# A change to a kernel

A Trainium2 kernel in Tile for eight cores. Each change is traced through the code before it is run; then its result is given, and at the end why.

## The inputs

From the reference program:

~~~python
kernel_name = 'mk_adj_resnorm_d4_adj_r2_918bee'
~~~

The reference program's inputs, by name, type and shape, before any split over the cores:

~~~text
x: bfloat16 [32, 256, 128]
adj: bfloat16 [32, 256, 256]
L0_gnn_W_t: bfloat16 [128, 128]
L0_gnn_b_t: bfloat16 [128]
L0_gnn_W_h: bfloat16 [128, 128]
L0_gnn_theta: bfloat16 [128, 128]
L1_gnn_eps: bfloat16 [1]
L1_gnn_W1: bfloat16 [128, 256]
L1_gnn_b1: bfloat16 [256]
L1_gnn_W2: bfloat16 [256, 128]
L1_gnn_b2: bfloat16 [128]
L2_gnn_w_se: bfloat16 [3, 128]
L2_gnn_b_se: bfloat16 [3]
L2_gnn_conv1_w: bfloat16 [128, 128, 1]
L2_gnn_bn1_g: bfloat16 [128]
L2_gnn_bn1_b: bfloat16 [128]
L2_gnn_bn1_m: bfloat16 [128]
L2_gnn_bn1_v: bfloat16 [128]
L2_gnn_conv2_w: bfloat16 [128, 128, 17]
L2_gnn_bn2_g: bfloat16 [128]
L2_gnn_bn2_b: bfloat16 [128]
L2_gnn_bn2_m: bfloat16 [128]
L2_gnn_bn2_v: bfloat16 [128]
L2_gnn_w_msg: bfloat16 [128, 128]
L2_gnn_b_msg: bfloat16 [128]
L2_gnn_w_ih: bfloat16 [384, 256]
L2_gnn_b_ih: bfloat16 [384]
L2_gnn_w_hh: bfloat16 [384, 128]
L2_gnn_b_hh: bfloat16 [384]
L3_gnn_W_q: bfloat16 [128, 128]
L3_gnn_W_k: bfloat16 [128, 128]
L3_gnn_W_v: bfloat16 [128, 128]
L3_gnn_W_e: bfloat16 [8, 1]
L3_gnn_W_o: bfloat16 [128, 128]
~~~

## The kernel

This version passes the check below.

~~~python
import ml_dtypes
import numpy as np
from concourse import bass, mybir
BF = mybir.dt.bfloat16
F32 = mybir.dt.float32
ACT = mybir.ActivationFunctionType
ALU = mybir.AluOpType
AX = mybir.AxisListType
NBAT = 4
NB = 1
NG = NBAT // NB
W = NB * 256
NBLK = NB * 2
NEG = -1.0e30
def input_shard_spec():
    c = ("core_a", "core_b", "hbm")
    return {"x": (c, None, None), "adj": (c, None, None)}
def _consts():
    bf = ml_dtypes.bfloat16
    eye = np.eye(128, dtype=np.float32)
    C = eye - 1.0 / 128
    J = np.full((128, 128), 1.0 / 128, np.float32)
    I3 = 3.0 * eye
    I2 = np.zeros((128, 2, 64), np.float32)
    for k in range(128):
        I2[k, :, k % 64] = 1.0
    pm = np.zeros((128, 2), np.float32)
    for k in range(128):
        pm[k, (k // 16) % 2] = 1.0
    big = np.concatenate([eye, C, J, I3, I2.reshape(128, 128), pm], axis=1)
    return big.astype(bf)
def kernel(tc, ins, outs):
    nc = tc.nc
    out = outs[0]
    from contextlib import ExitStack
    es = ExitStack()
    with es:
        const = es.enter_context(tc.tile_pool(name="const", bufs=1))
        wk = es.enter_context(tc.tile_pool(name="wk", bufs=4))
        ps = es.enter_context(tc.tile_pool(name="ps", bufs=8, space=bass.MemoryType.PSUM))
        def ct(shape, dt, name):
            return const.tile(shape, dt, name=name, tag=name)
        def psum(name="p", dt=F32):
            n = 512 if dt == F32 else 1024
            return ps.tile([128, n], dt, name=name, tag="p")
        mm = nc.tensor.matmul
        cst = ct([128, 642], BF, "cst")
        cdram = nc.inline_tensor(_consts(), name="cst_table")
        x_sb = ct([128, NBAT, 2, 128], BF, "x_sb")
        adj_sb = ct([128, NBAT, 512], BF, "adj_sb")
        xr = ins["x"][:, :, :].rearrange("b (p q) d -> p b q d", q=2)
        ar = ins["adj"][:, :, :].rearrange("b (p q) m -> p b (q m)", q=2)
        w_h = ct([128, 128], BF, "w_h")
        w_t = ct([128, 128], BF, "w_t")
        theta = ct([128, 128], BF, "theta")
        btc = ct([128, 1], BF, "btc")
        ld = nc.sync.dma_start
        ldA = nc.scalar.dma_start
        ld(out=adj_sb[:, 0:1], in_=ar[:, 0:1])
        ldA(out=cst[:], in_=cdram[:])
        ldA(out=x_sb[:, 0:2], in_=xr[:, 0:2])
        ld(out=w_t[:], in_=ins["L0_gnn_W_t"][:, :])
        ldA(out=theta[:], in_=ins["L0_gnn_theta"][:, :])
        ld(out=adj_sb[:, 1:2], in_=ar[:, 1:2])
        ldA(out=w_h[:], in_=ins["L0_gnn_W_h"][:, :])
        ld(out=x_sb[:, 2:4], in_=xr[:, 2:4])
        ld(out=adj_sb[:, 2:4], in_=ar[:, 2:4])
        nc.gpsimd.dma_start(out=btc[:], in_=ins["L0_gnn_b_t"][:].rearrange("(d o) -> d o", o=1))
        VR = {}
        rows = ct([32, 128], BF, "rows")
        nc.vector.memset(rows[:], 0.0)
        order = [
            ("L1_gnn_b1", 2), ("L1_gnn_b2", 1),
            ("L2_gnn_bn1_g", 1), ("L2_gnn_bn1_b", 1), ("L2_gnn_bn1_m", 1), ("L2_gnn_bn1_v", 1),
            ("L2_gnn_bn2_g", 1), ("L2_gnn_bn2_b", 1), ("L2_gnn_bn2_m", 1), ("L2_gnn_bn2_v", 1),
            ("L2_gnn_b_ih", 3), ("L2_gnn_b_hh", 3),
        ]
        r = 0
        vec_dmas = []
        for nme, k in order:
            VR[nme] = r
            vec_dmas.append((rows[r:r + k, :], ins[nme][:].rearrange("(k d) -> k d", d=128)))
            r += k
        VR["w_se"] = r
        vec_dmas.append((rows[r:r + 3, :], ins["L2_gnn_w_se"][:, :]))
        w1 = ct([128, 256], BF, "w1")
        w2 = ct([128, 2, 128], BF, "w2")
        eps_b = ct([128, 1], BF, "eps_b")
        c1w = ct([128, 128], BF, "c1w")
        c2w = ct([128, 128, 17], BF, "c2w")
        wmsg = ct([128, 128], BF, "wmsg")
        wih = ct([128, 3, 256], BF, "wih")
        whh = ct([128, 3, 128], BF, "whh")
        wq = ct([128, 128], BF, "wq")
        wkk = ct([128, 128], BF, "wkk")
        wv = ct([128, 128], BF, "wv")
        wo = ct([128, 128], BF, "wo")
        we = ct([128, 8], BF, "we")
        bmsg = ct([128, 128], BF, "bmsg")
        nc.vector.memset(bmsg[:], 0.0)
        ld(out=w1[:], in_=ins["L1_gnn_W1"][:, :])
        ld(out=w2[:], in_=ins["L1_gnn_W2"][:, :].rearrange("(k p) d -> p k d", p=128))
        ld(out=c1w[:], in_=ins["L2_gnn_conv1_w"][:, :, :].rearrange("o i k -> o (i k)"))
        nc.gpsimd.dma_start(out=c2w[:], in_=ins["L2_gnn_conv2_w"][:, :, :])
        for i, (o_, i_) in enumerate(vec_dmas):
            ld(out=o_, in_=i_)
            if i == 2:
                ld(out=eps_b[:], in_=ins["L1_gnn_eps"][:].rearrange("(o k) -> o k", o=1).broadcast_to([128, 1]))
        nc.gpsimd.dma_start(out=wih[:], in_=ins["L2_gnn_w_ih"][:, :].rearrange("(k p) d -> p k d", p=128))
        nc.gpsimd.dma_start(out=whh[:], in_=ins["L2_gnn_w_hh"][:, :].rearrange("(k p) d -> p k d", p=128))
        nc.gpsimd.dma_start(out=wmsg[:], in_=ins["L2_gnn_w_msg"][:, :])
        ld(out=wq[:], in_=ins["L3_gnn_W_q"][:, :])
        ld(out=wkk[:], in_=ins["L3_gnn_W_k"][:, :])
        ld(out=wv[:], in_=ins["L3_gnn_W_v"][:, :])
        ld(out=wo[:], in_=ins["L3_gnn_W_o"][:, :])
        ld(out=we[:], in_=ins["L3_gnn_W_e"][:, :].rearrange("h o -> o h").broadcast_to([128, 8]))
        ld(out=bmsg[0:1, :], in_=ins["L2_gnn_b_msg"][:].rearrange("(o d) -> o d", o=1))
        ident = cst[:, 0:128]
        Cc = cst[:, 128:256]
        Jm = cst[:, 256:384]
        I3 = cst[:, 384:512]
        I2 = cst[:, 512:640]
        pmb = cst[:, 640:642]
        ones = ct([128, 128], BF, "ones")
        nc.vector.memset(ones[:], 1.0)
        h1p = ct([128, NBAT, 272], BF, "h1p")
        nc.vector.memset(h1p[:, :, 0:8], 0.0)
        nc.vector.memset(h1p[:, :, 264:272], 0.0)
        BDv = ct([128, NBAT, 4, 4, 34], BF, "BDv")
        U = ct([128, NBAT * 2, 64], BF, "U")
        def fills(b):
            if b == 0:
                nc.gpsimd.memset(U[:], 0.0)
                nc.gpsimd.memset(U[:, :, 11:13], 1.0)
                nc.gpsimd.memset(U[:, :, 41:43], 1.0)
            nc.gpsimd.memset(BDv[:, b], 0.0)
            nc.gpsimd.memset(BDv[0:64, b, :, :, 16:17], 1.0)
            nc.gpsimd.memset(BDv[64:128, b, :, :, 33:34], 1.0)
        pm = ct([128, 2], F32, "pm")
        nc.vector.tensor_copy(out=pm[:], in_=pmb)
        adjT = ct([128, NBAT, 2, 256], BF, "adjT")
        mskT = ct([128, NBAT, 2, 256], BF, "mskT")
        AM = ct([128, NBAT, 2, 2, 256], BF, "AM")
        xT = ct([128, NBAT * 256], BF, "xT")
        mhalf = ct([128, NBAT * 2], F32, "mhalf")
        nc.vector.memset(mhalf[:], -0.5)
        def rsq(dst, src, eps):
            n = dst.shape[1]
            t = wk.tile([128, n], F32, name="rq", tag="rq")
            nc.vector.tensor_scalar(out=t[:], in0=src, scalar1=eps, scalar2=None, op0=ALU.add)
            nc.gpsimd.tensor_tensor(out=dst, in0=t[:], in1=mhalf[:, 0:n], op=ALU.pow)
        degn = ct([128, NBAT * 2], F32, "degn")
        normn = ct([128, NBAT * 2], F32, "normn")
        xs = ct([128, NBAT * 2, 128], BF, "xs")
        def prep(g):
            b0 = g * NB
            nc.vector.tensor_reduce(
                out=degn[:, b0 * 2:b0 * 2 + NBLK],
                in_=adj_sb[:, b0:b0 + NB].rearrange("p b (q m) -> p (b q) m", q=2),
                axis=AX.X, op=ALU.add)
            rsq(normn[:, b0 * 2:b0 * 2 + NBLK], degn[:, b0 * 2:b0 * 2 + NBLK], 1e-6)
            for k in range(NBLK):
                kk = b0 * 2 + k
                nc.vector.tensor_scalar(
                    out=xs[:, kk, :], in0=x_sb[:, b0 + k // 2, k % 2, :],
                    scalar1=normn[:, kk:kk + 1], scalar2=None, op0=ALU.mult)
            for b in range(b0, b0 + NB):
                tp = psum("adjt", BF)
                for qm in range(2):
                    for qn in range(2):
                        o = (qm * 2 + qn) * 128
                        nc.tensor.transpose(
                            tp[:, o:o + 128],
                            adj_sb[:, b, qn * 256:(qn + 1) * 256].rearrange("p (m q) -> p q m", q=2)[:, qm, :],
                            ident)
                nc.vector.tensor_copy(out=adjT[:, b].rearrange("p q n -> p (q n)"), in_=tp[:, 0:512])
            tp = psum("xt", BF)
            for k in range(NBLK):
                nc.tensor.transpose(tp[:, k * 128:(k + 1) * 128], x_sb[:, b0 + k // 2, k % 2, :], ident)
            nc.scalar.copy(out=xT[:, b0 * 256:b0 * 256 + W], in_=tp[:, 0:W])
        def prep_mask():
            nc.vector.tensor_scalar(
                out=mskT[:], in0=adjT[:], scalar1=0.0, scalar2=NEG, op0=ALU.is_equal, op1=ALU.mult)
            for h in range(2):
                nc.sync.dma_start(out=AM[0:64, :, :, h, :], in_=adjT[h * 64:(h + 1) * 64])
                nc.sync.dma_start(out=AM[64:128, :, :, h, :], in_=mskT[h * 64:(h + 1) * 64])
        cols = ct([128, 32], F32, "cols")
        hb = ct([128, 8], F32, "hb")
        w_hn = ct([128, 128], BF, "w_hn")
        w2c = ct([128, 2, 128], BF, "w2c")
        I1 = ct([128, 128], BF, "I1")
        b2c = ct([128, 1], F32, "b2c")
        def prep_w0():
            nc.vector.tensor_scalar(out=hb[:, 0:1], in0=btc[:], scalar1=0.5, scalar2=None, op0=ALU.mult)
            nc.vector.tensor_scalar(out=w_hn[:], in0=w_h[:], scalar1=-1.0, scalar2=None, op0=ALU.mult)
        def col(nme, k=0):
            c = VR[nme] + k
            return cols[:, c:c + 1]
        def prep_w1():
            tp = psum("vt", BF)
            nc.tensor.transpose(tp[:, 0:32], rows[:], ident[0:32, 0:32])
            nc.vector.tensor_copy(out=cols[:], in_=tp[:, 0:32])
            sm = wk.tile([128, 2], F32, name="sm", tag="sm")
            nc.vector.tensor_reduce(out=sm[:], in_=w2[:], axis=AX.X, op=ALU.add)
            nc.vector.tensor_scalar(out=sm[:], in0=sm[:], scalar1=1.0 / 128, scalar2=None, op0=ALU.mult)
            for k in range(2):
                nc.vector.tensor_scalar(out=w2c[:, k, :], in0=w2[:, k, :], scalar1=sm[:, k:k + 1], scalar2=None, op0=ALU.subtract)
            e1 = wk.tile([128, 1], F32, name="e1", tag="e1")
            nc.vector.tensor_scalar(out=e1[:], in0=eps_b[:], scalar1=1.0, scalar2=None, op0=ALU.add)
            nc.vector.tensor_scalar(out=I1[:], in0=ident, scalar1=e1[:], scalar2=None, op0=ALU.mult)
            b2b = wk.tile([128, 1], BF, name="b2b", tag="b2b")
            nc.vector.tensor_copy(out=b2b[:], in_=col("L1_gnn_b2"))
            p = psum("b2")
            mm(p[:, 0:1], Cc, b2b[:], start=True, stop=True)
            nc.vector.tensor_copy(out=b2c[:], in_=p[:, 0:1])
        bnv = ct([128, 4], F32, "bnv")
        c1s = ct([128, 128], BF, "c1s")
        c1T = ct([128, 128], BF, "c1T")
        c2T = ct([128, 17, 128], BF, "c2T")
        wmT = ct([128, 128], BF, "wmT")
        wiT = ct([128, 2, 3, 128], BF, "wiT")
        whT = ct([128, 3, 128], BF, "whT")
        seT = ct([128, 3], BF, "seT")
        gb = ct([128, 4], F32, "gb")
        def prep_w2a():
            for i in (1, 2):
                o = (i - 1) * 2
                g_, b_, m_, v_ = (col("L2_gnn_bn%d_%s" % (i, z)) for z in "gbmv")
                rs = wk.tile([128, 1], F32, name="rs", tag="rs")
                rsq(rs[:], v_, 1e-5)
                nc.vector.tensor_tensor(out=bnv[:, o:o + 1], in0=rs[:], in1=g_, op=ALU.mult)
                t = wk.tile([128, 1], F32, name="rt", tag="rt")
                nc.vector.tensor_tensor(out=t[:], in0=m_, in1=bnv[:, o:o + 1], op=ALU.mult)
                nc.vector.tensor_tensor(out=bnv[:, o + 1:o + 2], in0=b_, in1=t[:], op=ALU.subtract)
            nc.vector.tensor_scalar(out=c1s[:], in0=c1w[:], scalar1=bnv[:, 0:1], scalar2=None, op0=ALU.mult)
            nc.vector.tensor_copy(out=seT[:], in_=cols[:, VR["w_se"]:VR["w_se"] + 3])
            bi, bh = VR["L2_gnn_b_ih"], VR["L2_gnn_b_hh"]
            t = wk.tile([128, 2], F32, name="gt", tag="gt")
            nc.vector.tensor_tensor(out=t[:], in0=cols[:, bi:bi + 2], in1=cols[:, bh:bh + 2], op=ALU.add)
            nc.vector.tensor_scalar(out=gb[:, 0:2], in0=t[:], scalar1=0.5, scalar2=None, op0=ALU.mult)
            nc.vector.tensor_copy(out=gb[:, 2:3], in_=cols[:, bi + 2:bi + 3])
            nc.vector.tensor_scalar(out=gb[:, 3:4], in0=cols[:, bh + 2:bh + 3], scalar1=0.5, scalar2=None, op0=ALU.mult)
        def tr_into(srcs, dst_flat, scale=None, eng=None):
            n = len(srcs)
            for s in range(0, n, 8):
                m = min(8, n - s)
                tp = psum("wt", BF)
                for k in range(m):
                    nc.tensor.transpose(tp[:, k * 128:(k + 1) * 128], srcs[s + k], ident)
                dst = dst_flat[:, s * 128:(s + m) * 128]
                if scale is not None:
                    nc.vector.tensor_scalar(out=dst, in0=tp[:, 0:m * 128], scalar1=scale, scalar2=None, op0=ALU.mult)
                else:
                    (eng or nc.vector.tensor_copy)(out=dst, in_=tp[:, 0:m * 128])
        def prep_w2b():
            tr_into([c1w_s[:] for c1w_s in (c1s,)], c1T[:])
            tr_into([wmsg[:]], wmT[:])
            c2f = c2T[:].rearrange("i t o -> i (t o)")
            for lo in range(0, 17, 4):
                hi = min(17, lo + 4)
                tr_into([c2w[:, :, t] for t in range(lo, hi)], c2f[:, lo * 128:hi * 128])
                yield
            for c in range(2):
                tr_into([wih[:, g, c * 128:(c + 1) * 128] for g in range(3)],
                        wiT[:, c].rearrange("i g o -> i (g o)"))
                yield
            tr_into([whh[:, g, :] for g in range(2)], whT[:, 0:2].rearrange("i g o -> i (g o)"))
            tr_into([whh[:, 2, :]], whT[:, 2], scale=0.5)
            yield
        wqT = ct([128, 128], BF, "wqT")
        wkT = ct([128, 128], BF, "wkT")
        wvT = ct([128, 128], BF, "wvT")
        woT = ct([128, 128], BF, "woT")
        WB = ct([128, 4, 128], BF, "WB")
        def prep_w3():
            tr_into([wq[:]], wqT[:], scale=0.25)
            tr_into([wkk[:]], wkT[:])
            tr_into([wv[:]], wvT[:])
            p = psum("wo")
            mm(p[:, 0:128], wo[:], Cc, start=True, stop=True)
            nc.vector.tensor_copy(out=woT[:], in_=p[:, 0:128])
            nc.vector.tensor_tensor(
                out=WB[0:64].rearrange("k g (a j) -> k g a j", a=2),
                in0=I2[0:64].rearrange("k (a j) -> k a j", a=2).unsqueeze(1).broadcast_to([64, 4, 2, 64]),
                in1=we[0:64].rearrange("k (g a) -> k g a", a=2).unsqueeze(3).broadcast_to([64, 4, 2, 64]),
                op=ALU.mult)
            nc.vector.tensor_copy(out=WB[64:128], in_=I2[64:128].unsqueeze(1).broadcast_to([64, 4, 128]))
        def bslice(g):
            return range(g * NB, (g + 1) * NB)
        def lnN(c_ps, dst, nm):
            ss = wk.tile([128, NBLK], F32, name="ss" + nm, tag="ss")
            junk = wk.tile([128, 128], BF, name="jk" + nm, tag="jk")
            for k in range(NBLK):
                nc.scalar.activation(out=junk[:], in_=c_ps[:, k * 128:(k + 1) * 128], func=ACT.Square,
                                     scale=float(128 ** -0.5), accum_out=ss[:, k:k + 1])
            rs = wk.tile([128, NBLK], F32, name="rsn" + nm, tag="rsn")
            rsq(rs[:], ss[:], 1e-5)
            nc.vector.tensor_tensor(
                out=dst, in0=c_ps[:, 0:W].rearrange("p (k d) -> p k d", d=128),
                in1=rs[:].unsqueeze(2).broadcast_to([128, NBLK, 128]), op=ALU.mult)
        st = {}
        def wt(shape, dt, nm):
            return wk.tile(shape, dt, name=nm, tag=nm)
        def rowscale(rs, nm):
            dg = wt([128, NBLK, 128], BF, "dg")
            for k in range(NBLK):
                nc.gpsimd.tensor_scalar(out=dg[:, k, :], in0=ident, scalar1=rs[:, k:k + 1], scalar2=None, op0=ALU.mult)
            rb = psum("rb")
            mm(rb[:, 0:W], ones[:], dg[:].rearrange("p k n -> p (k n)"), start=True, stop=True)
            return rb
        def L0(g):
            b0 = g * NB
            gs = slice(b0 * 256, b0 * 256 + W)
            nrm = wt([128, W], F32, "nrm")
            nbp = rowscale(normn[:, b0 * 2:b0 * 2 + NBLK], "n")
            nc.scalar.copy(out=nrm[:], in_=nbp[:, 0:W])
            ap_ = psum("agg")
            for i, b in enumerate(bslice(g)):
                for q in range(2):
                    mm(ap_[:, i * 256:(i + 1) * 256], xs[:, b * 2 + q, :], adjT[:, b, q, :], start=q == 0, stop=q == 1)
            hs = wt([128, W], BF, "hs")
            nc.vector.tensor_tensor(out=hs[:], in0=ap_[:, 0:W], in1=nrm[:], op=ALU.mult)
            yield
            lg = psum("lg")
            mm(lg[:, 0:W], w_t[:], xT[:, gs], start=True, stop=True)
            t = wt([128, W], BF, "t0")
            nc.scalar.activation(out=t[:], in_=lg[:, 0:W], func=ACT.Tanh, scale=0.5, bias=hb[:, 0:1])
            gt = wt([128, W], BF, "g0")
            nc.vector.tensor_scalar(out=gt[:], in0=t[:], scalar1=0.5, scalar2=0.5, op0=ALU.mult, op1=ALU.add)
            yield
            het = psum("het")
            mm(het[:, 0:W], w_h[:], xT[:, gs], start=True, stop=True)
            Q = psum("Q")
            mm(Q[:, 0:W], w_hn[:], xT[:, gs], start=True, stop=False)
            mm(Q[:, 0:W], theta[:], hs[:], start=False, stop=True)
            yield
            u = wt([128, W], BF, "u0")
            nc.vector.tensor_tensor(out=u[:], in0=Q[:, 0:W], in1=gt[:], op=ALU.mult)
            o = wt([128, W], BF, "o0")
            nc.vector.tensor_tensor(out=o[:], in0=het[:, 0:W], in1=u[:], op=ALU.add)
            rl = wt([128, W], BF, "rl")
            nc.scalar.activation(out=rl[:], in_=o[:], func=ACT.Relu, scale=-1.0)
            ex = wt([128, W], BF, "ex")
            nc.scalar.activation(out=ex[:], in_=rl[:], func=ACT.Exp, scale=-1.0)
            xo = wt([128, W], BF, "xo")
            nc.gpsimd.tensor_tensor(out=xo[:], in0=xT[:, gs], in1=o[:], op=ALU.add)
            yield
            c = psum("c0")
            for k in range(NBLK):
                s = slice(k * 128, (k + 1) * 128)
                for j, tt in enumerate((xo, rl, ex)):
                    mm(c[:, s], tt[:, s], Cc, start=j == 0, stop=j == 2)
            x1 = wt([128, NBLK, 128], BF, "x1")
            yield
            lnN(c, x1[:], "0")
            st["x1", g] = x1
            yield
        def lnT(c, x_out, bias, eps, nm):
            sq = wt([128, W], BF, "sq")
            nc.scalar.activation(out=sq[:], in_=c[:, 0:W], func=ACT.Square, bias=bias if bias is not None else 0.0)
            csb = wt([128, W], BF, "csb")
            if bias is None:
                nc.scalar.copy(out=csb[:], in_=c[:, 0:W])
            else:
                nc.scalar.activation(out=csb[:], in_=c[:, 0:W], func=ACT.Identity, bias=bias)
            yield
            vp = psum("var")
            for k in range(NBLK):
                mm(vp[:, k:k + 1], sq[:, k * 128:(k + 1) * 128], Jm[:, 0:1], start=True, stop=True)
            rs = wt([128, NBLK], F32, "rsT")
            rsq(rs[:], vp[:, 0:NBLK], eps)
            yield
            rb = rowscale(rs, nm)
            nc.vector.tensor_tensor(out=x_out, in0=rb[:, 0:W], in1=csb[:], op=ALU.mult)
        def L1(g):
            x1 = st["x1", g]
            hp = psum("h1")
            first = True
            for i, b in enumerate(bslice(g)):
                cs = slice(i * 256, (i + 1) * 256)
                mm(hp[:, cs], x1[:, i * 2, :], adjT[:, b, 0, :], start=first, stop=False, skip_group_check=True)
                first = False
                mm(hp[:, cs], x1[:, i * 2 + 1, :], adjT[:, b, 1, :], start=False, stop=False, skip_group_check=True)
                for q in range(2):
                    k = i * 2 + q
                    mm(hp[:, k * 128:(k + 1) * 128], x1[:, k, :], I1[:], start=False, stop=True, skip_group_check=True)
            hT = wt([128, W], BF, "hT")
            nc.vector.tensor_copy(out=hT[:], in_=hp[:, 0:W])
            yield
            uT = wt([128, 2, W], BF, "uT")
            for k in range(2):
                up = psum("u1")
                mm(up[:, 0:W], w1[:, k * 128:(k + 1) * 128], hT[:], start=True, stop=True)
                if k == 0:
                    nc.scalar.activation(out=uT[:, k, :], in_=up[:, 0:W], func=ACT.Relu, bias=col("L1_gnn_b1", k))
                else:
                    nc.vector.tensor_scalar(out=uT[:, k, :], in0=up[:, 0:W], scalar1=col("L1_gnn_b1", k), scalar2=0.0,
                                            op0=ALU.add, op1=ALU.max)
            yield
            c = psum("c1")
            mm(c[:, 0:W], w2c[:, 0, :], uT[:, 0, :], start=True, stop=False, skip_group_check=True)
            mm(c[:, 0:W], w2c[:, 1, :], uT[:, 1, :], start=False, stop=False, skip_group_check=True)
            for k in range(NBLK):
                mm(c[:, k * 128:(k + 1) * 128], x1[:, k, :], ident, start=False, stop=True, skip_group_check=True)
            x2 = wt([128, W], BF, "x2T")
            yield from lnT(c, x2[:], b2c[:], 1e-5, "1")
            st["x2", g] = x2
            yield
        def L2(g):
            b0 = g * NB
            x2 = st["x2", g]
            p = psum("cv1")
            mm(p[:, 0:W], c1T[:], x2[:], start=True, stop=True)
            nc.scalar.activation(
                out=h1p[:, b0:b0 + NB, 8:264].rearrange("c b (p q) -> c b q p", q=2),
                in_=p[:, 0:W].rearrange("c (b q p) -> c b q p", b=NB, q=2),
                func=ACT.Relu, bias=bnv[:, 1:2])
            k0 = b0 * 2
            sp = psum("s")
            for k in range(NBLK):
                mm(sp[:, k * 3:k * 3 + 3], x2[:, k * 128:(k + 1) * 128], seT[:], start=True, stop=True)
            yield
            S = wt([128, NBLK, 3], F32, "S")
            nc.vector.tensor_copy(out=S[:], in_=sp[:, 0:NBLK * 3].rearrange("p (k c) -> p k c", c=3))
            Ug = U[:, k0:k0 + NBLK, :]
            nc.vector.tensor_copy(
                out=Ug[:, :, 32:44].rearrange("p k (r c) -> p k r c", c=6)[:, :, :, 0:3],
                in_=S[:].unsqueeze(2).broadcast_to([128, NBLK, 2, 3]))
            nc.vector.tensor_tensor(out=Ug[:, :, 35:38], in0=S[:], in1=Ug[:, :, 32:35], op=ALU.subtract)
            nc.vector.tensor_scalar(out=Ug[:, :, 0:3], in0=Ug[:, :, 32:35], scalar1=2.0, scalar2=None, op0=ALU.mult)
            nc.vector.tensor_scalar(out=Ug[:, :, 3:9], in0=Ug[:, :, 32:38],
                                    scalar1=2.0, scalar2=None, op0=ALU.mult)
            SQ = wt([128, NBLK, 3], F32, "SQ")
            nc.vector.tensor_tensor(out=SQ[:], in0=S[:], in1=S[:], op=ALU.mult)
            qn = wt([128, NBLK], F32, "qn")
            nc.vector.tensor_reduce(out=qn[:], in_=SQ[:], axis=AX.X, op=ALU.add, negate=True)
            nc.vector.tensor_copy(out=Ug[:, :, 9:10], in_=qn[:].unsqueeze(2))
            nc.vector.tensor_tensor(out=Ug[:, :, 10:11], in0=qn[:].unsqueeze(2), in1=Ug[:, :, 9:10], op=ALU.subtract)
            nc.vector.tensor_copy(out=Ug[:, :, 43:45], in_=Ug[:, :, 9:11])
            yield
            tp = psum("ut", BF)
            for k in range(NBLK):
                nc.tensor.transpose(tp[0:64, k * 128:(k + 1) * 128], Ug[:, k, :], ident)
            LT = wt([16, W], BF, "LT")
            RT = wt([16, W], BF, "RT")
            nc.vector.tensor_copy(out=LT[:], in_=tp[0:16, 0:W])
            nc.vector.tensor_copy(out=RT[:], in_=tp[32:48, 0:W])
            yield
            A = wt([128, NB, 2, 256], BF, "A")
            for i in range(NB):
                dp = psum("dist")
                for q in range(2):
                    k = i * 2 + q
                    mm(dp[:, q * 256:(q + 1) * 256], LT[:, k * 128:(k + 1) * 128], RT[:, i * 256:(i + 1) * 256],
                       start=True, stop=True)
                nc.scalar.activation(out=A[:, i].rearrange("p q n -> p (q n)"), in_=dp[:, 0:512], func=ACT.Exp)
                nc.vector.tensor_tensor(out=A[:, i], in0=A[:, i], in1=adjT[:, b0 + i], op=ALU.mult)
            yield
            mp = psum("msg")
            for k in range(NBLK):
                s = slice(k * 128, (k + 1) * 128)
                mm(mp[:, s], x2[:, s], wmT[:], start=True, stop=False)
                mm(mp[:, s], ones[:], bmsg[:], start=False, stop=True)
            msg = wt([128, NBLK, 128], BF, "msg")
            nc.vector.tensor_scalar(out=msg[:].rearrange("p k d -> p (k d)"), in0=mp[:, 0:W], scalar1=0.0, scalar2=None, op0=ALU.max)
            yield
            p = psum("cv2")
            for t in range(17):
                mm(p[:, 0:W], c2T[:, t, :], h1p[:, b0:b0 + NB, t:t + 256], start=t == 0, stop=t == 16)
            xc0 = wt([128, W], BF, "xc0")
            if True:
                for i in range(NB):
                    cs = slice(i * 256, (i + 1) * 256)
                    nc.vector.scalar_tensor_tensor(
                        out=xc0[:, cs].rearrange("c (q p) -> c q p", q=2),
                        in0=p[:, cs].rearrange("c (p q) -> c q p", q=2),
                        scalar=bnv[:, 2:3], in1=x2[:, cs].rearrange("c (q p) -> c q p", q=2),
                        op0=ALU.mult, op1=ALU.add)
            xc = wt([128, W], BF, "xc")
            nc.vector.tensor_scalar(out=xc[:], in0=xc0[:], scalar1=bnv[:, 3:4], scalar2=0.0, op0=ALU.add, op1=ALU.max)
            yield
            np_ = psum("nmp")
            for i in range(NB):
                for q in range(2):
                    mm(np_[:, i * 256:(i + 1) * 256], msg[:, i * 2 + q, :], A[:, i, q, :], start=q == 0, stop=q == 1)
            xn = wt([128, W], BF, "xn")
            nc.vector.tensor_copy(out=xn[:], in_=np_[:, 0:W])
            def gate(gi, with_h, with_i):
                p = psum("g%d" % gi)
                terms = []
                if with_h:
                    terms.append((whT[:, gi, :], x2))
                if with_i:
                    terms += [(wiT[:, 0, gi, :], xc), (wiT[:, 1, gi, :], xn)]
                for j, (w_, x_) in enumerate(terms):
                    mm(p[:, 0:W], w_, x_[:], start=j == 0, stop=j == len(terms) - 1)
                return p
            yield
            pr = gate(0, True, True)
            tr = wt([128, W], BF, "tr")
            nc.scalar.activation(out=tr[:], in_=pr[:, 0:W], func=ACT.Tanh, scale=0.5, bias=gb[:, 0:1])
            tr1 = wt([128, W], BF, "tr1")
            nc.vector.tensor_scalar(out=tr1[:], in0=tr[:], scalar1=1.0, scalar2=None, op0=ALU.add)
            yield
            ph = gate(2, True, False)
            v = wt([128, W], F32, "vv")
            nc.vector.scalar_tensor_tensor(out=v[:], in0=ph[:, 0:W], scalar=gb[:, 3:4], in1=tr1[:], op0=ALU.add, op1=ALU.mult)
            yield
            pn = gate(2, False, True)
            w_ = wt([128, W], F32, "ww")
            nc.vector.tensor_tensor(out=w_[:], in0=pn[:, 0:W], in1=v[:], op=ALU.add)
            nn = wt([128, W], BF, "nn")
            nc.scalar.activation(out=nn[:], in_=w_[:], func=ACT.Tanh, bias=gb[:, 2:3])
            yield
            pz = gate(1, True, True)
            tz = wt([128, W], BF, "tz")
            nc.scalar.activation(out=tz[:], in_=pz[:, 0:W], func=ACT.Tanh, scale=0.5, bias=gb[:, 1:2])
            d = wt([128, W], BF, "dd")
            nc.vector.tensor_tensor(out=d[:], in0=x2[:], in1=nn[:], op=ALU.subtract)
            e = wt([128, W], BF, "ee")
            nc.vector.tensor_tensor(out=e[:], in0=tz[:], in1=d[:], op=ALU.mult)
            pp = wt([128, W], BF, "pp")
            nc.vector.tensor_tensor(out=pp[:], in0=nn[:], in1=e[:], op=ALU.add)
            yield
            c = psum("c2")
            mm(c[:, 0:W], Cc, pp[:], start=True, stop=False)
            mm(c[:, 0:W], I3, x2[:], start=False, stop=True)
            x3 = wt([128, W], BF, "x3T")
            yield from lnT(c, x3[:], None, 4e-5, "2")
            st["x3", g] = x3
            yield
        def L3(g):
            b0 = g * NB
            x3 = st["x3", g]
            qp = psum("q")
            mm(qp[:, 0:W], wqT[:], x3[:], start=True, stop=True)
            qT = wt([128, W], BF, "qT")
            nc.vector.tensor_copy(out=qT[:], in_=qp[:, 0:W])
            yield
            kp = psum("k")
            mm(kp[:, 0:W], wkT[:], x3[:], start=True, stop=True)
            BDk = wt([128, NB * 4, 2, 64], BF, "BDk")
            for a in range(2):
                nc.vector.tensor_scalar(
                    out=BDk[:, :, a, :], in0=kp[:, 0:W].rearrange("p (k j) -> p k j", j=64),
                    scalar1=pm[:, a:a + 1], scalar2=None, op0=ALU.mult)
            yield
            vp = psum("v")
            for k in range(NBLK):
                s = slice(k * 128, (k + 1) * 128)
                mm(vp[:, s], x3[:, s], wvT[:], start=True, stop=True)
            for h in range(2):
                for a in range(2):
                    nc.vector.tensor_copy(
                        out=BDv[a * 64:(a + 1) * 64, b0:b0 + NB, :, :, a * 17:a * 17 + 16]
                        .rearrange("p b (q h) g d -> p h (b q) g d", h=2)[:, h],
                        in_=vp[h * 64:(h + 1) * 64, 0:W].rearrange("p (k g a d) -> p a k g d", a=2, g=4, d=16)[:, a])
            yield
            Ob = wt([128, NBLK, 128], BF, "Ob")
            for i, b in enumerate(bslice(g)):
                op_ = psum("o")
                first = True
                pend = None
                def pv(u):
                    nonlocal first
                    PT, qj = u
                    for gx in range(4):
                        for qi in range(2):
                            for h in range(2):
                                mm(op_[:, (qi * 4 + gx) * 34:(qi * 4 + gx) * 34 + 34],
                                   PT[:, gx, h, qi * 128:(qi + 1) * 128],
                                   BDv[:, b, qj * 2 + h, gx, :],
                                   start=first, stop=(qj == 1 and h == 1), skip_group_check=True)
                                first = False
                for qj in range(2):
                    S = [psum("S%d" % gx) for gx in range(4)]
                    for gx in range(4):
                        mm(S[gx][:], WB[:, gx, :], AM[:, b, qj].rearrange("p h n -> p (h n)"),
                           start=True, stop=False, skip_group_check=True)
                    for h in range(2):
                        for gx in range(4):
                            ks = slice(gx * 32, gx * 32 + 32)
                            mm(S[gx][:, h * 256:(h + 1) * 256],
                               BDk[ks, i * 4 + qj * 2 + h].rearrange("p a j -> p (a j)"),
                               qT[ks, i * 256:(i + 1) * 256],
                               start=False, stop=True, skip_group_check=True, tile_position=(gx * 32, 0))
                    PT = wt([128, 4, 2, 256], BF, "PT")
                    for gx in range(4):
                        nc.scalar.activation(out=PT[:, gx].rearrange("p h n -> p (h n)"), in_=S[gx][:], func=ACT.Exp)
                    yield
                    if pend is not None:
                        pv(pend)
                        yield
                    pend = (PT, qj)
                yield
                pv(pend)
                yield
                ov = op_[:, 0:272].rearrange("p (a d) -> p a d", d=17)
                rc = wt([128, 16, 1], F32, "rc")
                nc.vector.reciprocal(out=rc[:], in_=ov[:, :, 16:17])
                nc.vector.tensor_tensor(
                    out=Ob[:, i * 2:(i + 1) * 2, :].rearrange("p q (h d) -> p (q h) d", d=16),
                    in0=ov[:, :, 0:16], in1=rc[:].broadcast_to([128, 16, 16]), op=ALU.mult)
            yield
            tp = psum("ot", BF)
            for k in range(NBLK):
                nc.tensor.transpose(tp[:, k * 128:(k + 1) * 128], Ob[:, k, :], ident)
            OT = wt([128, W], BF, "OT")
            nc.vector.tensor_copy(out=OT[:], in_=tp[:, 0:W])
            yield
            c = psum("c3")
            for k in range(NBLK):
                s = slice(k * 128, (k + 1) * 128)
                mm(c[:, s], OT[:, s], woT[:], start=True, stop=False)
                mm(c[:, s], x3[:, s], ident, start=False, stop=True)
            yield
            lnN(c, y_sb[:, b0 * 2:b0 * 2 + NBLK, :], "3")
            yield
        y_sb = ct([128, NBAT * 2, 128], BF, "y_sb")
        every = ct([128, 8, NBAT * 2, 128], BF, "every")
        def send(g):
            b0 = g * NB
            ksl = slice(b0 * 2, b0 * 2 + NBLK)
            with tc.collective(replica_groups=[list(range(8))], shared_outs=[every[:]], sems=1) as cc:
                (recv,) = cc.sems
                inc = cc.remote_dma_broadcast_einops(
                    every[:, :, ksl, :].rearrange("p r k d -> p r (k d)"),
                    y_sb[:, ksl, :].rearrange("p k d -> p (k d)"), remote_sem=recv, repeat="R p f -> S p R f")
                cc.wait_inc(recv, inc, acquire=[every[:]])
            orr = out[:, :, :].rearrange("(r b) (p q) d -> p r b (q d)", b=NBAT, q=2)
            for b in range(b0, b0 + NB):
                nc.sync.dma_start(out=orr[:, :, b, :],
                                  in_=every[:, :, b * 2:b * 2 + 2, :].rearrange("p r q d -> p r (q d)"))
        def thread(g):
            prep(g)
            yield
            if g == 0:
                prep_w0()
            yield from L0(g)
            if g == 0:
                prep_w1()
            fills(g)
            if g == NG - 1:
                prep_mask()
            yield from L1(g)
            yield from L2(g)
            yield from L3(g)
            send(g)
        def weights():
            prep_w2a()
            yield
            yield from prep_w2b()
            prep_w3()
        ths = [thread(g) for g in range(NG)]
        wth = weights()
        SKEW = 6
        WSTART = 7
        n = 0
        live = list(range(NG))
        while live:
            for g in list(live):
                if n >= g * SKEW:
                    try:
                        next(ths[g])
                    except StopIteration:
                        live.remove(g)
            if n >= WSTART:
                next(wth, None)
            n += 1
~~~

## The check

Each version is built for the chip and then run in the instruction-level simulator with its race detector on. The run must end, and the outputs must be finite and agree with the reference within bounds. A version can fail by a data race, a semaphore race, a deadlock, NaN or inf, wrong values, a read of memory that it has not written, or a refusal by the build. The simulator fills memory that was never written with NaN and refuses most reads of bytes that still belong to an earlier tile. Tile gives a tile its slot at its first write; tiles of one tag take their slots in the order in which the code first writes them, while other ready work may be reordered; a deadlock over slots is found when the kernel is built.

## Change 1, to the kernel above

~~~diff
--- before.py
+++ after.py
@@ -653,8 +653,8 @@
             prep_w3()
         ths = [thread(g) for g in range(NG)]
         wth = weights()
-        SKEW = 6
-        WSTART = 7
+        SKEW = 1
+        WSTART = 6
         n = 0
         live = list(range(NG))
         while live:
~~~

### Trace

1. The diff has one hunk with two constants.
   - `SKEW = 6` becomes `SKEW = 1`: it alters when threads 1 to 3 are traced, and so the mix of pool tags `p` (8 PSUM slots) and the `wk` tags (4 slots each).
   - `WSTART = 7` becomes `WSTART = 6`: it alters when `weights()` is first advanced. Its first piece is `prep_w2a`, which touches `cols`, `bnv`, `c1s`, `seT`, `gb`.
   - No shape, operand, engine or allocation size changes, so no space sum is needed.

2. Trips of the driver loop for thread 0, which starts at n=0 since `n >= g * SKEW` is 0 >= 0.
   - n=0: `prep(0)`, then the yield after it.
   - n=1: `prep_w0()` and L0 up to the yield after `hs`.
   - n=2: up to the yield after `gt`.
   - n=3: `het` and `Q`.
   - n=4: `u` to `xo`.
   - n=5: the `c0` matmuls and the yield after `x1 = wt(...)`.
   - n=6: `lnN(c, x1[:], "0")`, `st["x1", g] = x1`, yield.
   - n=7: L0 ends, then `prep_w1()`, `fills(0)`, and L1 up to its `hT` yield.

   So `prep_w1` is traced at n=7. SKEW does not move this, because g=0 always starts at 0.

3. Trips of the weights generator. `if n >= WSTART: next(wth, None)` comes after the `for g` loop in each trip. With 7, trip n=7 ran thread 0 first, hence `prep_w1`, then `prep_w2a`. With 6, `prep_w2a` is traced at the end of trip n=6, a whole trip ahead of `prep_w1`.

4. Does `prep_w2a` need anything from `prep_w1`? It reads `g_, b_, m_, v_ = (col("L2_gnn_bn%d_%s" % (i, z)) for z in "gbmv")`, and `col` returns `cols[:, c:c + 1]`. Its first instruction on that data is `rsq(rs[:], v_, 1e-5)`, whose `tensor_scalar` has `in0=src`, here column 6 of `cols` (b1 takes 0 and 1, b2 takes 2, bn1 g, b, m, v take 3 to 6). It also copies `cols[:, VR["w_se"]:VR["w_se"] + 3]` to `seT` and sums the bias columns into `gb`.

5. Who writes `cols` before that? Its allocation is `cols = ct([128, 32], F32, "cols")`, with no memset beside it. The sole write is `nc.vector.tensor_copy(out=cols[:], in_=tp[:, 0:32])` in `prep_w1`. The DMAs fill `rows`, not `cols`, and `rows` reaches `cols` only through that transpose and copy. Nothing at n=0 to 6 writes `cols`.

6. Could the scheduler move the write ahead of the read? Dependencies follow traced order: a read traced first, then a write, is a write-after-read, which holds the write behind the read. Reordering takes only work that is ready, so the copy stays after the reads. The read meets bytes without a value on every schedule. The tile has not even had its first write, so it has no data of its own.

7. Remaining order effects of SKEW=1. `prep_mask` runs at thread 3's n=10, after `prep(3)` at n=3 and well before thread 0 enters L3; `mskT` and `AM` are whole by then. `U` is cleared by `fills(0)` at n=7, ahead of any L2 (thread 0 enters at n=12). `c2T` is traced over n=7 to 11, `wiT` at 12 and 13, `whT` at 14, `prep_w3` at 15, all ahead of their readers; `cv2` comes at n=17. These close.

8. Slots under four close threads. Call a the trip of thread 0's first `PT`. The `PT` writes run T0q0, T0q1, T1q0, T1q1, T2q0, T2q1. The sixth takes T0q1's slot, freed by T0's second `pv` at a+4, traced after the write at a+3. That `pv` needs only `op_` of thread 0, already held, and an existing `PT`, so no new slot. Waiting score banks (T2q1's four plus two `op_`, then T3's) may fill the eight banks, but that `pv` is ready work and may go ahead. No cycle is found there. `x1`, `x2T` and `x3T` hold one tile per thread, four in four slots.

9. Weighing. The read of `cols` in `prep_w2a` at n=6 before its only write at n=7 is certain on every schedule and comes early. Left to run on, NaN would pass into `bnv`, `seT` and `gb` and the outputs, but the unwritten read is met first. A slot deadlock is merely possible and step 8 finds no cycle. The forecast is a failure by a read of memory never written.

Verdict before the run: it reads memory that it has not written, or goes out of bounds (chance of passing: 3 in 100).

### Result

The version read memory that it had not written, or went out of bounds.

~~~text
concourse.bass_interp.WorkerFailure: Worker process crashed during simulation: 1 (exit code 1), 2 (exit code 1), 3 (exit code 1), 4 (exit code 1), 5 (exit code 1), 6 (exit code 1), 7 (exit code 1)
Worker 1 raised RuntimeError: Attempt to read data for sbuf tensor cols_182 (id: 41) accessed memory that's uninitialized
(The other workers' errors are in this exception's `raised`, and on stderr.)
~~~

## Trying a fix

Steps 3 to 6 found this fault. The message's `cols_182` (id 41) is the tile `cols`, read uninitialized by `prep_w2a` after `WSTART = 6` put it ahead of `prep_w1`. The repair must trace that write first; calling `prep_w1` at the head of `weights()` keeps both constants.

~~~diff
--- before.py
+++ after.py
@@ -638,6 +638,4 @@
                 prep_w0()
             yield from L0(g)
-            if g == 0:
-                prep_w1()
             fills(g)
             if g == NG - 1:
@@ -648,4 +646,5 @@
             send(g)
         def weights():
+            prep_w1()
             prep_w2a()
             yield
~~~

`cols` is now written at the end of trip 6, just before `prep_w2a` reads it, and `w2c`, `I1` and `b2c` are traced before thread 0's L1 in trip 7. The banks `vt` and `b2` join at most three that the threads hold then, of eight. The remaining risk is `SKEW = 1`: the `PT` and score slots in L3, where the needed second `pv` already has its bank. A pass is likely. Chance of passing: 86 in 100.

The patched version passed the check.

The pass confirms the order and shows no slot deadlock at `SKEW = 1`; the patched version was not run on a chip. The patch cures the fault and gives up neither constant. `prep_w1` now hangs on `WSTART`: L1 of thread 0 reads `I1` in trip 7, ahead of `weights()` in that trip, so a start at 7 or later would read it unwritten. That limit is counted, not run.

## Why change 1 failed

The deciding rule comes from the code and the message: a read traced ahead of a tile's only write finds no value, and the write-after-read dependency then keeps that write behind it. Before the change, `WSTART = 7` and thread 0's place ahead of `weights()` within the trip protected these lines. A chip would likewise take whatever bytes lay there into `bnv`, `seT` and `gb`: wrong results, not only a checker's objection (not run).

The trace in hindsight. The forecast was right, and steps 3 to 5 decided it. Step 8 places the slot wait one write too early. Tile takes slots from a free pool, and T1's first `pv`, traced at a+3 ahead of T2q1's write, has released T1q0's slot, so the sixth `PT` need not take T0q1's. It is the seventh, T3q0 at a+3, left out of the step's list, that must wait for a `pv` traced after it: T0's second or T2's first, both at a+4, or T1's second at a+5. Steps 2 and 7 recount as given: L0 of thread 0 ends and `prep_w1` is traced at n=7, L2 of thread 0 begins at n=12, and `cv2` comes at n=17. Step 8 leaned in part on a guess about the scheduler ("may go ahead"). The patched version keeps `SKEW = 1` and passed, so the doubt about a slot deadlock is settled there: its L3 code and the four-slot `PT` tag are unchanged.

To carry over. When a change moves the start trip of a generator that shares a driver loop with others, list what each of its pieces reads and writes, and find the trips in which the writers of what it reads and the readers of what it writes are traced; each read must come later in traced order than the write whose value it needs.
